# A change to a kernel

A Trainium2 kernel in Tile for eight cores. Each change is traced through the code before it is run; then its result is given, and at the end why.

## The kernel

This version passes the check below. Lines that stand in the diff are not repeated here, as marked.

~~~python
from concourse import mybir
import concourse.bass as bass
BF = mybir.dt.bfloat16
F32 = mybir.dt.float32
# ... lines 5 to 10 stand in the diff
LN_EPS = 1e-5
RMS_EPS = 1.1920929e-07
# ... lines 13 to 18 stand in the diff
        "L0_attn_kc_b": (a, None),
        "L0_attn_vc_w": (a, None, None, None),
        "L0_attn_vc_b": (a, None),
        "L0_attn_w_comb": (None, a),
        "L0_attn_b_comb": (a,),
        "L0_attn_w_out": (a, None),
        "L0_ffn_w1": (a, None),
        "L0_ffn_b1": (a,),
        "L0_ffn_w2": (None, a),
    }
# ... lines 29 to 95 stand in the diff
                                compare_op=ALU.is_ge, fill=NEG, base=0, channel_multiplier=-1)
        nc.gpsimd.affine_select(out=smask[:, :, 1], in_=smask[:, :, 1], pattern=[[0, 2], [-1, 128]],
                                compare_op=ALU.is_ge, fill=NEG, base=0, channel_multiplier=1)
        cmask = T([128, NB, 4, 16], BF, "cmask")
        nc.gpsimd.memset(cmask[:], 0.0)
        for r in range(2):
            nc.gpsimd.affine_select(out=cmask[64 * r:64 * r + 64], in_=cmask[64 * r:64 * r + 64],
                                    pattern=[[-2, NB], [0, 4], [1, 16]], compare_op=ALU.is_ge,
                                    fill=NEG, base=-r, channel_multiplier=0)
        selz = T([128, 2, 4, 16], BF, "selz")
# ... lines 106 to 175 stand in the diff
            for hh in range(2):
                o0 = 128 * kv + 64 * hh
                nc.tensor.transpose(tpp[:, o0:o0 + 64], pos[:, kv, 2 * hh:2 * hh + 2].rearrange("t r i -> t (r i)"),
                                    ident[0:64, 0:64])
        nc.vector.tensor_copy(out=posT[:].rearrange("p a b t -> p (a b t)"), in_=tpp[:, 0:256])
        qT = T([128, 2, 1024], BF, "qT")
# ... lines 182 to 215 stand in the diff
        nc.vector.tensor_scalar(out=thr[:, 0], in0=pthr[:, 0:2], scalar1=1.0 / 262144, scalar2=1e-8,
                                op0=ALU.mult, op1=ALU.max)
        nc.vector.tensor_scalar(out=thr[:, 1], in0=thr[:, 0], scalar1=-0.5, scalar2=None, op0=ALU.mult)
        nc.vector.tensor_scalar(out=thr[:, 0], in0=thr[:, 0], scalar1=0.5, scalar2=None, op0=ALU.mult)
        w1T = T([128, 2, 128], BF, "w1T")
        w2T = T([128, 2, 128], BF, "w2T")
        for i, (w, wT) in enumerate(((w1[:], w1T), (w2[:].rearrange("p c f -> p (c f)"), w2T))):
            lo = wp.tile([128, 256], BF, name="lo")
            wt = wp.tile([128, 256], BF, name="wt")
            nc.vector.tensor_scalar(out=lo[:], in0=w, scalar1=thr[:, 1, i:i + 1], scalar2=None, op0=ALU.is_lt)
            nc.vector.scalar_tensor_tensor(out=wt[:], in0=w, scalar=thr[:, 0, i:i + 1], in1=lo[:],
                                           op0=ALU.is_gt, op1=ALU.subtract)
            tpw = misc(BF, "tpw")
# ... lines 229 to 323 stand in the diff
                                     qT[64 * r:64 * r + 64, hh, 128 * b:128 * b + 128],
                                     kT[64 * r:64 * r + 64, hh, 128 * (b - 1 + k0):128 * (b + 1)],
                                     start=False, stop=True, tile_position=(64 * r, 0), skip_group_check=True)
# ... lines 327 to 358 stand in the diff
                                     start=(k == k0), stop=(k == 1))
            ov = o_ps[:, 0:260].rearrange("p (h d) -> p h d", h=4)
            sc = wp.tile([128, 4], F32, name="sc")
            nc.vector.reciprocal(out=sc[:], in_=ov[:, :, 64])
            nc.vector.tensor_tensor(out=sc[:], in0=sc[:], in1=gl[:, 4 * b:4 * b + 4], op=ALU.mult)
# ... lines 364 to 398 stand in the diff
~~~

## The check

Each version is built for the chip and then run in the instruction-level simulator with its race detector on. The run must end, and the outputs must be finite and agree with the reference within bounds. A version can fail by a data race, a semaphore race, a deadlock, NaN or inf, wrong values, a read of memory that it has not written, or a refusal by the build. The simulator fills memory that was never written with NaN and refuses most reads of bytes that still belong to an earlier tile. Tile gives a tile its slot at its first write; tiles of one tag take their slots in the order in which the code first writes them, while other ready work may be reordered; a deadlock over slots is found when the kernel is built.

## Change 1, to the kernel above

~~~diff
--- before.py
+++ after.py
@@ -5,6 +5,7 @@
 ACT = mybir.ActivationFunctionType
 ALU = mybir.AluOpType
 AX = mybir.AxisListType
+ET = mybir.EngineType
 NB = 8
 NEG = -1.0e30
 SCALE = 64 ** (-0.5)
@@ -13,6 +14,7 @@
 def input_shard_spec():
     a = ("core_a", "core_b", "hbm")
     return {
+        "L0_attn_inp": (None, a, None),
         "L0_attn_k_pos": (a, None, None),
         "L0_attn_v_pos": (a, None, None),
         "L0_attn_kc_w": (a, None, None, None),
@@ -29,67 +31,126 @@
 def kernel(tc, ins, outs):
     nc = tc.nc
     ins = {k: v[(slice(None),) * len(v.shape)] for k, v in ins.items()}
-    inp = ins["L0_attn_inp"][0]
     out = outs[0][0]
     groups = [list(range(8))]
-    pid = nc.sync.partition_id()
     with tc.sbuf_pool(name="const", bufs=1) as cp, \
-         tc.sbuf_pool(name="work", bufs=2) as wp, \
+         tc.sbuf_pool(name="work", bufs=3) as wp, \
          tc.psum_pool(name="ps_s", bufs=2) as ps_s, \
-         tc.psum_pool(name="ps_t", bufs=1) as ps_t, \
-         tc.psum_pool(name="ps_m", bufs=2) as ps_m:
+         tc.psum_pool(name="ps_t", bufs=2) as ps_t, \
+         tc.psum_pool(name="ps_m", bufs=2) as ps_m, \
+         tc.manual_schedule(engines={ET.PE, ET.Activation, ET.DVE, ET.Pool, ET.SP}):
         def T(shape, dt, name):
             return cp.tile(shape, dt, name=name)
         def misc(dt=F32, name="misc"):
             return ps_m.tile([128, 512] if dt == F32 else [128, 1024], dt, name=name, tag="misc")
+        def big(name="s_ps"):
+            return ps_s.tile([128, 2, 512], F32, name=name, tag="s_ps")
+        xt = T([128, 256], BF, "xt")
+        nc.sync.dma_start(out=xt[:], in_=ins["L0_attn_inp"][0])
+        rmsw = T([128, 256], BF, "rmsw")
+        nc.scalar.dma_start(out=rmsw[:], in_=ins["L0_attn_rms_w"].partition_broadcast(128))
         w1 = T([128, 256], BF, "w1")
         w2 = T([128, 2, 128], BF, "w2")
-        xt = T([128, NB, 256], BF, "xt")
         nc.scalar.dma_start(out=w1[:], in_=ins["L0_ffn_w1"])
         nc.scalar.dma_start(out=w2[:], in_=ins["L0_ffn_w2"].rearrange("(c p) f -> p c f", p=128))
-        for c in range(4):
-            nc.sync.dma_start(out=xt[:, 2 * c:2 * c + 2],
-                              in_=inp[256 * c:256 * c + 256].rearrange("(b p) d -> p b d", p=128))
-        wqkv = T([128, 2, 2, 256], BF, "wqk")
-        wv = T([128, 2, 268], BF, "wv")
-        wsrc = ins["L0_attn_w_qkv"].rearrange("(c p) n -> p c n", p=128)
-        for s in range(2):
-            nc.sync.dma_start(out=wqkv[:, :, s], in_=wsrc[:, :, bass.ds(pid * 256 + 2048 * s, 256)])
-        nc.sync.dma_start(out=wv[:, :, 0:256], in_=wsrc[:, :, bass.ds(pid * 256 + 4096, 256)])
-        nc.gpsimd.dma_start(out=wv[:, :, 256:268], in_=ins["L0_attn_w_comb"].rearrange("(c p) n -> p c n", p=128))
-        rmsw = T([128, 2], BF, "rmsw")
-        nc.gpsimd.dma_start(out=rmsw[:], in_=ins["L0_attn_rms_w"].rearrange("(c p) -> p c", p=128))
-        pos = T([64, 2, 4, 64], BF, "pos")
-        nc.sync.dma_start(out=pos[:, 0], in_=ins["L0_attn_k_pos"].rearrange("h t i -> t h i"))
-        nc.sync.dma_start(out=pos[:, 1], in_=ins["L0_attn_v_pos"].rearrange("h t i -> t h i"))
-        bcomb = T([128, 12], BF, "bcomb")
-        nc.gpsimd.dma_start(out=bcomb[:], in_=ins["L0_attn_b_comb"].partition_broadcast(128))
-        b1 = T([128, 1], BF, "b1")
-        nc.gpsimd.dma_start(out=b1[:], in_=ins["L0_ffn_b1"].rearrange("(p o) -> p o", o=1))
-        b2 = T([128, 256], BF, "b2")
-        nc.gpsimd.dma_start(out=b2[:], in_=ins["L0_ffn_b2"].partition_broadcast(128))
-        cbias = T([128, 2, 4, 2, 64], BF, "cbias")
-        nc.gpsimd.memset(cbias[:], 0.0)
-        nc.gpsimd.dma_start(out=cbias[0:16, 0, :, 0, :], in_=ins["L0_attn_kc_b"].partition_broadcast(16))
-        nc.gpsimd.dma_start(out=cbias[0:16, 1, :, 0, :], in_=ins["L0_attn_vc_b"].partition_broadcast(16))
-        wconv = T([128, 2, 2, 64, 64], BF, "wconv")
-        for kv, nm in ((0, "L0_attn_kc_w"), (1, "L0_attn_vc_w")):
-            for hh in range(2):
-                for r in range(2):
-                    nc.sync.dma_start(out=wconv[64 * r:64 * r + 64, kv, hh],
-                                      in_=ins[nm][2 * hh + r].rearrange("o i t -> i o t"))
-        wout = T([128, 2, 256], BF, "wout")
-        nc.sync.dma_start(out=wout[:], in_=ins["L0_attn_w_out"].rearrange("(c p) n -> p c n", p=128))
-        xres = T([128, 256], BF, "xres")
-        nc.sync.dma_start(out=xres[:], in_=inp[bass.ds(pid * 128, 128), :])
         ident = T([128, 128], BF, "ident")
         nc.gpsimd.memset(ident[:], 1.0)
         nc.gpsimd.affine_select(out=ident[:], in_=ident[:], pattern=[[1, 128]], compare_op=ALU.is_equal,
                                 fill=0.0, base=0, channel_multiplier=-1)
+        paya = T([128, 2, 128], BF, "paya")
+        payb = T([128, 130], F32, "payb")
+        asum = payb[:, 128:130]
+        st = T([128, 6], F32, "st")
+        mv = T([128, 2], F32, "mv")
+        rr = T([128, 2], F32, "rr")
+        xw = T([128, 256], F32, "xw")
+        xr = T([128, 256], BF, "xr")
+        xn = T([128, 256], BF, "xn")
+        nc.vector.bn_stats(out=st[:], in_=xt[:])
+        nc.vector.bn_aggr(out=mv[:], in_=st[:])
+        nc.vector.tensor_scalar(out=rr[:, 0:1], in0=mv[:, 1:2], scalar1=1.0 + RMS_EPS,
+                                scalar2=RMS_EPS * LN_EPS, op0=ALU.mult, op1=ALU.add)
+        nc.vector.tensor_scalar(out=rr[:, 1:2], in0=mv[:, 1:2], scalar1=LN_EPS, scalar2=None, op0=ALU.add)
+        nc.vector.reciprocal(out=rr[:], in_=rr[:])
+        nc.scalar.activation(out=rr[:], in_=rr[:], func=ACT.Sqrt)
+        nc.vector.scalar_tensor_tensor(out=xw[:], in0=xt[:], scalar=mv[:, 0:1], in1=rmsw[:],
+                                       op0=ALU.subtract, op1=ALU.mult)
+        nc.vector.tensor_scalar(out=xr[:], in0=xw[:], scalar1=rr[:, 0:1], scalar2=None, op0=ALU.mult)
+        tpx = misc(BF, "tpx")
+        for c in range(2):
+            nc.tensor.transpose(tpx[:, 128 * c:128 * c + 128], xr[:, 128 * c:128 * c + 128], ident[:])
+        nc.scalar.copy(out=paya[:].rearrange("p c t -> p (c t)"), in_=tpx[:, 0:256])
+        nc.vector.tensor_scalar(out=xn[:], in0=xt[:], scalar1=mv[:, 0:1], scalar2=rr[:, 1:2],
+                                op0=ALU.subtract, op1=ALU.mult)
+        nc.vector.tensor_reduce(out=asum[:, 0:1], in_=w1[:], axis=AX.X, op=ALU.add, apply_absolute_value=True)
+        nc.vector.tensor_reduce(out=asum[:, 1:2], in_=w2[:].rearrange("p c f -> p (c f)"), axis=AX.X, op=ALU.add,
+                                apply_absolute_value=True)
+        tpn = misc(BF, "tpn")
+        for c in range(2):
+            nc.tensor.transpose(tpn[:, 128 * c:128 * c + 128], xn[:, 128 * c:128 * c + 128], ident[:])
+        nc.scalar.copy(out=payb[:, 0:128].bitcast(BF), in_=tpn[:, 0:256])
+        alla = T([128, 8, 2, 128], BF, "alla")
+        allb = T([128, 8, 130], F32, "allb")
+        with tc.collective(replica_groups=groups, shared_outs=[alla[:]], sems=1) as cc:
+            (recv,) = cc.sems
+            cc.remote_dma_broadcast_einops(alla[:].rearrange("p r c t -> p r (c t)"),
+                                           paya[:].rearrange("p c t -> p (c t)"), remote_sem=recv,
+                                           repeat="R p f -> S p R f")
+            cc.wait_inc(recv, 16, acquire=[alla[:]])
+        with tc.collective(replica_groups=groups, shared_outs=[allb[:]], sems=1) as cc:
+            (recv,) = cc.sems
+            cc.remote_dma_broadcast_einops(allb[:], payb[:], remote_sem=recv, repeat="R p f -> S p R f")
+            cc.wait_inc(recv, 16, acquire=[allb[:]])
+        pid = nc.sync.partition_id()
+        wqk = T([128, 2, 2, 256], BF, "wqk")
+        wv = T([128, 2, 268], BF, "wv")
+        wsrc = ins["L0_attn_w_qkv"].rearrange("(c p) n -> p c n", p=128)
+        for s in range(2):
+            nc.sync.dma_start(out=wqk[:, :, s], in_=wsrc[:, :, bass.ds(pid * 256 + 2048 * s, 256)])
+        nc.sync.dma_start(out=wv[:, :, 0:256], in_=wsrc[:, :, bass.ds(pid * 256 + 4096, 256)])
+        pos = T([64, 2, 4, 64], BF, "pos")
+        nc.sync.dma_start(out=pos[:, 0], in_=ins["L0_attn_k_pos"].rearrange("h t i -> t h i"))
+        nc.sync.dma_start(out=pos[:, 1], in_=ins["L0_attn_v_pos"].rearrange("h t i -> t h i"))
+        nc.scalar.dma_start(out=wv[:, :, 256:268], in_=ins["L0_attn_w_comb"].rearrange("(c p) n -> p c n", p=128))
+        b1 = T([128, 1], BF, "b1")
+        nc.scalar.dma_start(out=b1[:], in_=ins["L0_ffn_b1"].rearrange("(p o) -> p o", o=1))
+        bcomb = T([128, 12], BF, "bcomb")
+        nc.scalar.dma_start(out=bcomb[:], in_=ins["L0_attn_b_comb"].partition_broadcast(128))
+        cbias = T([128, 2, 4, 2, 64], BF, "cbias")
+        nc.vector.memset(cbias[:], 0.0)
+        wconv = T([128, 2, 2, 64, 64], BF, "wconv")
+        def conv_load(kv, hh, pieces):
+            n = 64 // pieces
+            nm = ("L0_attn_kc_w", "L0_attn_vc_w")[kv]
+            for r in range(2):
+                for j in range(pieces):
+                    nc.sync.dma_start(out=wconv[64 * r:64 * r + 64, kv, hh, n * j:n * j + n],
+                                      in_=ins[nm][2 * hh + r, n * j:n * j + n].rearrange("o i t -> i o t"))
+        conv_load(0, 0, 4)
+        nc.sync.dma_start(out=cbias[0:16, 0, :, 0, :], in_=ins["L0_attn_kc_b"].partition_broadcast(16))
+        conv_load(0, 1, 1)
+        nc.sync.dma_start(out=cbias[0:16, 1, :, 0, :], in_=ins["L0_attn_vc_b"].partition_broadcast(16))
+        wout = T([128, 2, 256], BF, "wout")
+        nc.sync.dma_start(out=wout[:], in_=ins["L0_attn_w_out"].rearrange("(c p) n -> p c n", p=128))
+        conv_load(1, 0, 1)
+        b2 = T([128, 256], BF, "b2")
+        nc.sync.dma_start(out=b2[:], in_=ins["L0_ffn_b2"].partition_broadcast(128))
+        conv_load(1, 1, 1)
+        ident64 = T([128, 64], BF, "ident64")
+        for g in range(2):
+            nc.vector.tensor_copy(out=ident64[64 * g:64 * g + 64], in_=ident[64 * g:64 * g + 64, 64 * g:64 * g + 64])
         ones = T([128, 128], BF, "ones")
-        nc.gpsimd.memset(ones[:], 1.0)
+        nc.vector.memset(ones[:], 1.0)
         onesf = T([128, 128], F32, "onesf")
-        nc.gpsimd.memset(onesf[:], 1.0)
+        nc.vector.memset(onesf[:], 1.0)
+        vaug = T([128, NB, 4, 65], BF, "vaug")
+        nc.vector.memset(vaug[:, :, :, 64:65], 1.0)
+        ckbd = T([128, 2, 2, 2, 16], BF, "ckbd")
+        nc.vector.memset(ckbd[:], 0.0)
+        cvbd = T([128, 2, 2, 16], BF, "cvbd")
+        nc.vector.memset(cvbd[:], 0.0)
+        cvW = T([128, 2, 256], BF, "cvW")
+        nc.vector.memset(cvW[:], 0.0)
         smask = T([128, 2, 2, 128], BF, "smask")
         nc.gpsimd.memset(smask[:], 0.0)
         nc.gpsimd.affine_select(out=smask[:, :, 0], in_=smask[:, :, 0], pattern=[[0, 2], [1, 128]],
@@ -106,70 +167,6 @@
         nc.gpsimd.memset(selz[:], 1.0)
         nc.gpsimd.affine_select(out=selz[:], in_=selz[:], pattern=[[-16, 2], [-32, 4], [-1, 16]],
                                 compare_op=ALU.is_equal, fill=0.0, base=0, channel_multiplier=1)
-        sel = T([128, 2, 16], BF, "sel")
-        with nc.allow_low_precision("0/1 selector"):
-            nc.vector.tensor_reduce(out=sel[:], in_=selz[:].rearrange("p t c n -> p t n c"), axis=AX.X, op=ALU.add)
-        selv = T([128, 2, 4, 2, 4, 16], BF, "selv")
-        nc.gpsimd.memset(selv[:], 0.0)
-        for h in range(4):
-            for pr in range(2):
-                nc.gpsimd.tensor_copy(out=selv[:, :, h, pr, h, :], in_=sel[:])
-        vaug = T([128, NB, 4, 65], BF, "vaug")
-        nc.gpsimd.memset(vaug[:, :, :, 64:65], 1.0)
-        ckbd = T([128, 2, 2, 16], BF, "ckbd")
-        nc.gpsimd.memset(ckbd[:], 0.0)
-        cvbd = T([128, 2, 256], BF, "cvbd")
-        nc.gpsimd.memset(cvbd[:], 0.0)
-        asum = T([128, 2], F32, "asum")
-        nc.vector.tensor_reduce(out=asum[:, 0:1], in_=w1[:], axis=AX.X, op=ALU.add, apply_absolute_value=True)
-        nc.vector.tensor_reduce(out=asum[:, 1:2], in_=w2[:].rearrange("p c f -> p (c f)"), axis=AX.X, op=ALU.add,
-                                apply_absolute_value=True)
-        asall = T([128, 8, 2], F32, "asall")
-        with tc.collective(replica_groups=groups, shared_outs=[asall[:]], sems=1) as cc:
-            (recv,) = cc.sems
-            cc.remote_dma_broadcast_einops(asall[:], asum[:], remote_sem=recv, repeat="R p f -> S p R f")
-            cc.wait_inc(recv, 16, acquire=[asall[:]])
-        st = T([128, NB, 6], F32, "st")
-        mean = T([128, NB], F32, "mean")
-        dm = T([128, NB], F32, "dm")
-        var = T([128, NB], F32, "var")
-        vv = T([128, 2, NB], F32, "vv")
-        rr = T([128, 2, NB], F32, "rr")
-        xr = T([128, NB, 256], BF, "xr")
-        xn = T([128, NB, 256], BF, "xn")
-        xrT = T([128, 2, 1024], BF, "xrT")
-        xnT = T([128, 2, 1024], BF, "xnT")
-        for g in range(2):
-            bs = slice(4 * g, 4 * g + 4)
-            for b in range(4 * g, 4 * g + 4):
-                nc.vector.bn_stats(out=st[:, b], in_=xt[:, b])
-            me, mo = st[:, bs, 1], st[:, bs, 4]
-            nc.vector.tensor_tensor(out=mean[:, bs], in0=me, in1=mo, op=ALU.add)
-            nc.vector.tensor_tensor(out=dm[:, bs], in0=me, in1=mo, op=ALU.subtract)
-            nc.vector.tensor_scalar(out=mean[:, bs], in0=mean[:, bs], scalar1=0.5, scalar2=None, op0=ALU.mult)
-            nc.vector.tensor_tensor(out=var[:, bs], in0=st[:, bs, 2], in1=st[:, bs, 5], op=ALU.add)
-            nc.vector.tensor_tensor(out=dm[:, bs], in0=dm[:, bs], in1=dm[:, bs], op=ALU.mult)
-            nc.vector.tensor_scalar(out=dm[:, bs], in0=dm[:, bs], scalar1=0.25, scalar2=None, op0=ALU.mult)
-            nc.vector.scalar_tensor_tensor(out=var[:, bs], in0=var[:, bs], scalar=1.0 / 256, in1=dm[:, bs],
-                                           op0=ALU.mult, op1=ALU.add)
-            nc.vector.tensor_scalar(out=vv[:, 0, bs], in0=var[:, bs], scalar1=1.0 + RMS_EPS,
-                                    scalar2=RMS_EPS * LN_EPS, op0=ALU.mult, op1=ALU.add)
-            nc.vector.tensor_scalar(out=vv[:, 1, bs], in0=var[:, bs], scalar1=LN_EPS, scalar2=None, op0=ALU.add)
-            nc.vector.reciprocal(out=vv[:, :, bs], in_=vv[:, :, bs])
-            nc.scalar.activation(out=rr[:, :, bs], in_=vv[:, :, bs], func=ACT.Sqrt)
-            for b in range(4 * g, 4 * g + 4):
-                nc.vector.tensor_scalar(out=xr[:, b], in0=xt[:, b], scalar1=mean[:, b:b + 1],
-                                        scalar2=rr[:, 0, b:b + 1], op0=ALU.subtract, op1=ALU.mult)
-                nc.gpsimd.tensor_scalar(out=xn[:, b], in0=xt[:, b], scalar1=mean[:, b:b + 1],
-                                        scalar2=rr[:, 1, b:b + 1], op0=ALU.subtract, op1=ALU.mult)
-            tp = misc(BF, "tp")
-            for c in range(2):
-                for j in range(4):
-                    nc.tensor.transpose(tp[:, 512 * c + 128 * j:512 * c + 128 * j + 128],
-                                        xr[:, 4 * g + j, 128 * c:128 * c + 128], ident[:])
-            for c in range(2):
-                nc.vector.tensor_scalar(out=xrT[:, c, 512 * g:512 * g + 512], in0=tp[:, 512 * c:512 * c + 512],
-                                        scalar1=rmsw[:, c:c + 1], scalar2=None, op0=ALU.mult)
         posT = T([128, 2, 2, 64], BF, "posT")
         tpp = misc(BF, "tpp")
         for kv in range(2):
@@ -182,34 +179,34 @@
         kT = T([128, 2, 1024], BF, "kT")
         kvp = T([128, 2, 2, 64, 16], BF, "kvp")
         gz = T([128, NB, 12], F32, "gz")
-        for g in range(2):
-            cols = slice(512 * g, 512 * g + 512)
-            for hh in range(2):
-                for s, dst in ((0, qT), (1, kT)):
-                    pq = misc(F32, "pq")
-                    for c in range(2):
-                        nc.tensor.matmul(pq[:], wqkv[:, c, s, 128 * hh:128 * hh + 128], xrT[:, c, cols],
-                                         start=(c == 0), stop=(c == 1))
-                    nc.scalar.copy(out=dst[:, hh, cols], in_=pq[:])
-                nc.vector.tensor_tensor(out=kvp[:, 0, hh, :, 8 * g:8 * g + 8],
-                                        in0=kT[:, hh, cols].rearrange("p (n t) -> p t n", t=64),
-                                        in1=posT[:, 0, hh].unsqueeze(2).broadcast_to([128, 64, 8]), op=ALU.add)
-                pv = misc(F32, "pv")
-                for c in range(2):
-                    nc.tensor.matmul(pv[:], wv[:, c, 128 * hh:128 * hh + 128], xrT[:, c, cols],
-                                     start=(c == 0), stop=(c == 1))
-                nc.vector.tensor_tensor(out=kvp[:, 1, hh, :, 8 * g:8 * g + 8],
-                                        in0=pv[:].rearrange("p (n t) -> p t n", t=64),
-                                        in1=posT[:, 1, hh].unsqueeze(2).broadcast_to([128, 64, 8]), op=ALU.add)
-            for b in range(4 * g, 4 * g + 4):
-                pv = misc(F32, "pvb")
-                for c in range(2):
-                    nc.tensor.matmul(pv[:, 0:268], xrT[:, c, 128 * b:128 * b + 128], wv[:, c, :],
-                                     start=(c == 0), stop=(c == 1))
-                nc.scalar.copy(out=vaug[:, b, :, 0:64], in_=pv[:, 0:256].rearrange("p (h d) -> p h d", h=4))
-                nc.vector.tensor_tensor(out=gz[:, b], in0=pv[:, 256:268], in1=bcomb[:], op=ALU.add)
+        def proj(lhs):
+            ps = big("pj")
+            for c in range(2):
+                for g in range(2):
+                    nc.tensor.matmul(ps[:, g], lhs(c), alla[:, 4 * g:4 * g + 4, c, :], start=(c == 0), stop=(c == 1))
+            return ps[:].rearrange("p g t -> p (g t)")
+        def put_kvp(kv, hh, ps):
+            nc.vector.tensor_tensor(out=kvp[:, kv, hh], in0=ps.rearrange("p (n t) -> p t n", t=64),
+                                    in1=posT[:, kv, hh].unsqueeze(2).broadcast_to([128, 64, 16]), op=ALU.add)
+        def proj_v(hh):
+            put_kvp(1, hh, proj(lambda c: wv[:, c, 128 * hh:128 * hh + 128]))
+        def vnat(b):
+            pv = misc(F32, "pvb")
+            for c in range(2):
+                nc.tensor.matmul(pv[:, 0:268], alla[:, b, c, :], wv[:, c, :], start=(c == 0), stop=(c == 1))
+            nc.scalar.copy(out=vaug[:, b, :, 0:64], in_=pv[:, 0:256].rearrange("p (h d) -> p h d", h=4))
+            nc.vector.tensor_tensor(out=gz[:, b], in0=pv[:, 256:268], in1=bcomb[:], op=ALU.add)
+        for hh in range(2):
+            for s, dst in ((0, qT), (1, kT)):
+                ps = proj(lambda c: wqk[:, c, s, 128 * hh:128 * hh + 128])
+                if s == 0:
+                    nc.vector.tensor_copy(out=dst[:, hh], in_=ps)
+                else:
+                    nc.scalar.copy(out=dst[:, hh], in_=ps)
+                    put_kvp(0, hh, ps)
         as2 = T([128, 2], F32, "as2")
-        nc.vector.tensor_reduce(out=as2[:], in_=asall[:].rearrange("p r s -> p s r"), axis=AX.X, op=ALU.add)
+        nc.vector.tensor_reduce(out=as2[:], in_=allb[:, :, 128:130].rearrange("p r s -> p s r"),
+                                axis=AX.X, op=ALU.add)
         pthr = misc(F32, "pthr")
         nc.tensor.matmul(pthr[:, 0:2], onesf[:], as2[:], start=True, stop=True)
         thr = T([128, 2, 2], F32, "thr")
@@ -229,95 +226,119 @@
             for c in range(2):
                 nc.tensor.transpose(tpw[:, 128 * c:128 * c + 128], wt[:, 128 * c:128 * c + 128], ident[:])
             nc.vector.tensor_copy(out=wT[:].rearrange("p c f -> p (c f)"), in_=tpw[:, 0:256])
-        for g in range(2):
-            tp = misc(BF, "tp")
-            for c in range(2):
-                for j in range(4):
-                    nc.tensor.transpose(tp[:, 512 * c + 128 * j:512 * c + 128 * j + 128],
-                                        xn[:, 4 * g + j, 128 * c:128 * c + 128], ident[:])
-            nc.vector.tensor_copy(out=xnT[:, :, 512 * g:512 * g + 512],
-                                  in_=tp[:].rearrange("p (c t) -> p c t", c=2))
         gT = T([128, 1024], BF, "gT")
         for g in range(2):
             ph = misc(F32, "ph")
             for c in range(2):
-                nc.tensor.matmul(ph[:], w1T[:, c], xnT[:, c, 512 * g:512 * g + 512], start=(c == 0), stop=(c == 1))
+                nc.tensor.matmul(ph[:], w1T[:, c], allb[:, 4 * g:4 * g + 4, 64 * c:64 * c + 64].bitcast(BF),
+                                 start=(c == 0), stop=(c == 1))
             nc.scalar.activation(out=gT[:, 512 * g:512 * g + 512], in_=ph[:], func=ACT.Gelu, bias=b1[:])
+        for b in range(NB):
+            vnat(b)
+        sel = T([128, 2, 16], BF, "sel")
+        self_ = T([128, 2, 16], F32, "self")
+        nc.vector.tensor_reduce(out=self_[:], in_=selz[:].rearrange("p t c n -> p t n c"), axis=AX.X, op=ALU.add)
+        nc.vector.tensor_copy(out=sel[:], in_=self_[:])
         gth = T([128, NB, 12], F32, "gth")
-        nc.scalar.activation(out=gth[:], in_=gz[:], func=ACT.Tanh, scale=0.5)
-        nc.vector.tensor_scalar(out=gth[:], in0=gth[:], scalar1=0.5, scalar2=0.5, op0=ALU.mult, op1=ALU.add)
+        gl = T([128, NB * 4], F32, "gl")
         gv = gth[:].rearrange("p b (h g) -> p (b h) g", g=3)
-        gl = T([128, NB * 4], F32, "gl")
-        nc.vector.tensor_tensor(out=gl[:], in0=gv[:, :, 0], in1=gv[:, :, 1], op=ALU.add)
-        csb = T([128, 2, 4, 2, 64], BF, "csb")
-        ck_ps = []
-        for kv in range(2):
+        def gates():
+            nc.scalar.activation(out=gth[:], in_=gz[:], func=ACT.Tanh, scale=0.5)
+            nc.vector.tensor_scalar(out=gth[:], in0=gth[:], scalar1=0.5, scalar2=0.5, op0=ALU.mult, op1=ALU.add)
+            nc.vector.tensor_tensor(out=gl[:], in0=gv[:, :, 0], in1=gv[:, :, 1], op=ALU.add)
+        csk = T([128, 4, 2, 64], F32, "csk")
+        csv_ = T([128, 4, 2, 64], BF, "csv")
+        def conv(kv, hh, small=False):
+            if small:
+                cps = [ps_t.tile([128, 512], F32, name="cps_t", tag="t_ps") for _ in range(2)]
+                cps = [t[:] for t in cps]
+            else:
+                cb = big("cps")
+                cps = [cb[:, r] for r in range(2)]
+            for tp_ in range(32):
+                c = tp_ % 4
+                for r in range(2):
+                    nc.tensor.matmul(
+                        cps[r][32 * c:32 * c + 32, 0:128],
+                        kvp[64 * r:64 * r + 64, kv, hh, 2 * tp_:2 * tp_ + 2].rearrange("p t n -> p (t n)"),
+                        wconv[64 * r:64 * r + 64, kv, hh].rearrange("p o t -> p t o")[:, 2 * tp_:2 * tp_ + 2],
+                        start=(tp_ < 4), stop=(tp_ >= 28), tile_position=(64 * r, 32 * c), skip_group_check=True)
+            dst = (csk, csv_)[kv]
+            for r in range(2):
+                nc.vector.tensor_tensor(out=dst[:, 2 * hh + r].rearrange("p t o -> p (t o)"),
+                                        in0=cps[r][:, 0:128],
+                                        in1=cbias[:, kv, 2 * hh + r].rearrange("p t o -> p (t o)"), op=ALU.add)
+        def pick(src, s, name):
+            ps = misc(F32, name)
             for hh in range(2):
-                cps = ps_s.tile([128, 2, 512], F32, name="s_ps", tag="s_ps")
-                for tp_ in range(32):
-                    c = tp_ % 4
-                    for r in range(2):
-                        nc.tensor.matmul(
-                            cps[32 * c:32 * c + 32, r, 0:128],
-                            kvp[64 * r:64 * r + 64, kv, hh, 2 * tp_:2 * tp_ + 2].rearrange("p t n -> p (t n)"),
-                            wconv[64 * r:64 * r + 64, kv, hh].rearrange("p o t -> p t o")[:, 2 * tp_:2 * tp_ + 2],
-                            start=(tp_ < 4), stop=(tp_ >= 28), tile_position=(64 * r, 32 * c), skip_group_check=True)
-                nc.vector.tensor_tensor(out=csb[:, kv, 2 * hh:2 * hh + 2].rearrange("p r t o -> p r (t o)"),
-                                        in0=cps[:, :, 0:128],
-                                        in1=cbias[:, kv, 2 * hh:2 * hh + 2].rearrange("p r t o -> p r (t o)"), op=ALU.add)
-            if kv == 0:
-                ckp = misc(F32, "ckp")
+                for r in range(2):
+                    for t in range(2):
+                        nc.tensor.matmul(ps[64 * r:64 * r + 64, 16 * hh:16 * hh + 16], src[:, 2 * hh + r, t],
+                                         s[:, t], start=(t == 0), stop=(t == 1), tile_position=(0, 64 * r))
+            return ps
+        csf = T([128, 32, 16], F32, "csf")
+        cneg = T([128, 32], F32, "cneg")
+        csum = T([128, 32], F32, "csum")
+        pc = T([128, 32, 16], BF, "pc")
+        pcT = T([128, 4, 128], BF, "pcT")
+        cstate = {}
+        def comp0():
+            ckp = pick(csk, self_, "ckp")
+            for r in range(2):
+                src = ckp[64 * r:64 * r + 64, 0:32].rearrange("p (h n) -> p h n", h=2)
+                nc.vector.tensor_copy(out=ckbd[64 * r:64 * r + 64, 0, :, r, :], in_=src)
+                nc.vector.tensor_tensor(out=ckbd[64 * r:64 * r + 64, 1, :, r, :], in0=src,
+                                        in1=ckbd[64 * r:64 * r + 64, 0, :, r, :], op=ALU.subtract)
+        def comp1():
+            cs = misc(F32, "cs")
+            nc.tensor.matmul(cs[:], ident[:], cmask[:].rearrange("p b h n -> p (b h n)"), start=True, stop=True,
+                             skip_group_check=True)
+            for b in range(NB):
                 for hh in range(2):
-                    for r in range(2):
-                        for t in range(2):
-                            nc.tensor.matmul(ckp[64 * r:64 * r + 64, 16 * hh:16 * hh + 16], csb[:, 0, 2 * hh + r, t],
-                                             sel[:, t], start=(t == 0), stop=(t == 1), tile_position=(0, 64 * r))
-                for r in range(2):
-                    nc.vector.tensor_copy(out=ckbd[64 * r:64 * r + 64, :, r, :],
-                                          in_=ckp[64 * r:64 * r + 64, 0:32].rearrange("p (h n) -> p h n", h=2))
-                cs = misc(F32, "cs")
-                nc.tensor.matmul(cs[:], ident[:], cmask[:].rearrange("p b h n -> p (b h n)"), start=True, stop=True, skip_group_check=True)
-                for b in range(NB):
-                    for hh in range(2):
-                        o0 = 64 * b + 32 * hh
+                    o0 = 64 * b + 32 * hh
+                    for e in range(2):
                         nc.tensor.matmul(cs[:, o0:o0 + 32], qT[:, hh, 128 * b:128 * b + 128],
-                                         ckbd[:, hh].rearrange("p r n -> p (r n)"), start=False,
+                                         ckbd[:, e, hh].rearrange("p r n -> p (r n)"), start=False,
                                          stop=True, skip_group_check=True)
-                csv = cs[:].rearrange("p (a n) -> p a n", n=16)
-                cneg = T([128, 32], F32, "cneg")
-                nc.vector.tensor_reduce(out=cneg[:], in_=csv, axis=AX.X, op=ALU.max, negate=True)
-                csf = T([128, 32, 16], F32, "csf")
-                nc.vector.tensor_tensor(out=csf[:], in0=csv, in1=cneg[:].unsqueeze(2).broadcast_to([128, 32, 16]),
-                                        op=ALU.add)
-                nc.scalar.activation(out=csf[:], in_=csf[:], func=ACT.Exp, scale=SCALE)
-                csum = T([128, 32], F32, "csum")
-                nc.vector.tensor_reduce(out=csum[:], in_=csf[:], axis=AX.X, op=ALU.add)
-                nc.vector.reciprocal(out=csum[:], in_=csum[:])
-                nc.vector.tensor_tensor(out=csum[:], in0=csum[:], in1=gv[:, :, 2], op=ALU.mult)
-                pc = T([128, 32, 16], BF, "pc")
-                nc.vector.tensor_tensor(out=pc[:], in0=csf[:], in1=csum[:].unsqueeze(2).broadcast_to([128, 32, 16]),
-                                        op=ALU.mult)
-                pct = misc(BF, "pct")
-                for j in range(4):
-                    nc.tensor.transpose(pct[:, 128 * j:128 * j + 128],
-                                        pc[:, 8 * j:8 * j + 8].rearrange("p a n -> p (a n)"), ident[:])
-                pcT = T([128, 4, 128], BF, "pcT")
-                nc.vector.tensor_copy(out=pcT[:].rearrange("p j q -> p (j q)"), in_=pct[:, 0:512])
-            else:
-                cvp = misc(F32, "cvp")
-                for h in range(4):
-                    for t in range(2):
-                        nc.tensor.matmul(cvp[:, 64 * h:64 * h + 64], selv[:, t, h].rearrange("p a h n -> p (a h n)"),
-                                         csb[:, 1, h, t], start=(t == 0), stop=(t == 1))
-                for pr in range(2):
-                    nc.vector.tensor_copy(out=cvbd[64 * pr:64 * pr + 64, pr], in_=cvp[64 * pr:64 * pr + 64, 0:256])
-        part = T([128, NB, 256], BF, "part")
-        for b in range(NB):
+            v = cs[:].rearrange("p (a n) -> p a n", n=16)
+            nc.vector.tensor_reduce(out=cneg[:], in_=v, axis=AX.X, op=ALU.max, negate=True)
+            nc.vector.tensor_tensor(out=csf[:], in0=v, in1=cneg[:].unsqueeze(2).broadcast_to([128, 32, 16]),
+                                    op=ALU.add)
+            nc.scalar.activation(out=csf[:], in_=csf[:], func=ACT.Exp, scale=SCALE)
+        def comp2():
+            nc.vector.tensor_reduce(out=csum[:], in_=csf[:], axis=AX.X, op=ALU.add)
+            nc.vector.reciprocal(out=csum[:], in_=csum[:])
+            nc.vector.tensor_tensor(out=csum[:], in0=csum[:], in1=gv[:, :, 2], op=ALU.mult)
+            nc.gpsimd.tensor_tensor(out=pc[:], in0=csf[:], in1=csum[:].unsqueeze(2).broadcast_to([128, 32, 16]),
+                                    op=ALU.mult)
+        def comp3():
+            pct = misc(BF, "pct")
+            for j in range(4):
+                nc.tensor.transpose(pct[:, 128 * j:128 * j + 128],
+                                    pc[:, 8 * j:8 * j + 8].rearrange("p a n -> p (a n)"), ident[:])
+            nc.scalar.copy(out=pcT[:].rearrange("p j q -> p (j q)"), in_=pct[:, 0:512])
+        def compv():
+            cvp = pick(csv_, sel, "cvp")
+            for r in range(2):
+                nc.vector.tensor_copy(out=cvbd[64 * r:64 * r + 64, :, r, :],
+                                      in_=cvp[64 * r:64 * r + 64, 0:32].rearrange("p (h n) -> p h n", h=2))
+            cw = misc(F32, "cw")
+            for par in range(2):
+                for hh in range(2):
+                    p0 = 64 * par + 32 * hh
+                    nc.tensor.matmul(cw[p0:p0 + 32, 0:256], cvbd[:, hh].rearrange("p r n -> p (r n)"), wout[:, hh],
+                                     start=True, stop=True, tile_position=(0, p0), skip_group_check=True)
+            nc.vector.tensor_copy(out=cvW[0:64, 0], in_=cw[0:64, 0:256])
+            nc.scalar.copy(out=cvW[64:128, 1], in_=cw[64:128, 0:256])
+        S, ST, OS = {}, {}, {}
+        oT = T([128, NB, 2, 128], BF, "oT")
+        def step_s(b):
             k0 = 1 if b == 0 else 0
-            s_ps = ps_s.tile([128, 2, 512], F32, name="s_ps", tag="s_ps")
+            s_ps = big()
             sv = s_ps[:].rearrange("p r (h k c) -> p r h k c", h=2, k=2)
             for r in range(2):
-                nc.tensor.matmul(sv[:, r, :, k0:2], ident[:], smask[:, :, k0:2], start=True, stop=True, skip_group_check=True)
+                nc.tensor.matmul(sv[:, r, :, k0:2], ident[:], smask[:, :, k0:2], start=True, stop=True,
+                                 skip_group_check=True)
             for hh in range(2):
                 for r in range(2):
                     nc.tensor.matmul(sv[:, r, hh, k0:2].rearrange("p k c -> p (k c)"),
@@ -327,32 +348,45 @@
             negm = wp.tile([128, 2, 2], F32, name="negm")
             nc.vector.tensor_reduce(out=negm[:], in_=sv[:, :, :, k0:2].rearrange("p r h k c -> p r h (k c)") if k0 == 0
                                     else sv[:, :, :, 1], axis=AX.X, op=ALU.max, negate=True)
-            diag = wp.tile([128, 2, 2, 128], BF, name="diag")
-            for r in range(2):
-                for hh in range(2):
-                    nc.vector.tensor_scalar(out=diag[:, r, hh], in0=ident[:], scalar1=negm[:, r, hh:hh + 1],
-                                            scalar2=None, op0=ALU.mult)
-            st_ps = ps_t.tile([128, 2, 512], F32, name="st_ps", tag="st_ps")
-            tv = st_ps[:].rearrange("p r (k h c) -> p r k h c", k=2, h=2)
-            for r in range(2):
-                nc.tensor.matmul(tv[:, r, k0:2], ones[:],
-                                 diag[:, r].unsqueeze(1).broadcast_to([128, 2 - k0, 2, 128]), start=True, stop=True, skip_group_check=True)
+            dg = wp.tile([128, 2, 2, 64], BF, name="dg")
+            nc.vector.tensor_tensor(out=dg[:].rearrange("p r h c -> p (r h) c"),
+                                    in0=ident64[:].unsqueeze(1).broadcast_to([128, 4, 64]),
+                                    in1=negm[:].rearrange("p r h -> p (r h)").unsqueeze(2).broadcast_to([128, 4, 64]),
+                                    op=ALU.mult)
+            S[b] = dg
+        def step_t(b):
+            k0 = 1 if b == 0 else 0
+            dg = S.pop(b)
+            pT = wp.tile([128, 2, 2, 2, 128], BF, name="pT")
+            tv = []
+            for r in range(2):
+                t_ps = ps_t.tile([128, 512], F32, name="t_ps", tag="t_ps")
+                tv.append(t_ps[:].rearrange("p (k h c) -> p k h c", k=2, h=2))
+            for r in range(2):
+                for g in range(2):
+                    nc.tensor.matmul(tv[r][:, k0:2, :, 64 * g:64 * g + 64], ones[64 * g:64 * g + 64],
+                                     dg[64 * g:64 * g + 64, r].unsqueeze(1).broadcast_to([64, 2 - k0, 2, 64]),
+                                     start=True, stop=True, tile_position=(64 * g, 0), skip_group_check=True)
             for k in range(k0, 2):
                 for hh in range(2):
                     for r in range(2):
                         kb = b - 1 + k
-                        nc.tensor.matmul(tv[:, r, k, hh], kT[64 * r:64 * r + 64, hh, 128 * kb:128 * kb + 128],
+                        nc.tensor.matmul(tv[r][:, k, hh], kT[64 * r:64 * r + 64, hh, 128 * kb:128 * kb + 128],
                                          qT[64 * r:64 * r + 64, hh, 128 * b:128 * b + 128],
                                          start=False, stop=True, tile_position=(64 * r, 0),
                                          skip_group_check=True)
-            pT = wp.tile([128, 2, 2, 2, 128], BF, name="pT")
-            nc.scalar.activation(out=pT[:, :, k0:2], in_=tv[:, :, k0:2], func=ACT.Exp, scale=SCALE)
-            for k in range(k0, 2):
-                sg = 1 if k == 1 else -1
-                nc.gpsimd.affine_select(out=pT[:, :, k], in_=pT[:, :, k], pattern=[[0, 2], [0, 2], [sg, 128]],
-                                        compare_op=ALU.is_ge, fill=0.0, base=0, channel_multiplier=-sg)
+            for r in range(2):
+                nc.scalar.activation(out=pT[:, r, k0:2], in_=tv[r][:, k0:2], func=ACT.Exp, scale=SCALE)
+                for k in range(k0, 2):
+                    sg = 1 if k == 1 else -1
+                    nc.gpsimd.affine_select(out=pT[:, r, k], in_=pT[:, r, k], pattern=[[0, 2], [sg, 128]],
+                                            compare_op=ALU.is_ge, fill=0.0, base=0, channel_multiplier=-sg)
+            ST[b] = pT
+        def step_pv(b):
+            k0 = 1 if b == 0 else 0
+            pT = ST.pop(b)
             o_ps = misc(F32, "o_ps")
-            for h in range(4):
+            for h in (0, 2, 1, 3):
                 hh, r = h // 2, h % 2
                 for k in range(k0, 2):
                     nc.tensor.matmul(o_ps[:, 65 * h:65 * h + 65], pT[:, r, k, hh], vaug[:, b - 1 + k, h],
@@ -364,35 +398,76 @@
             osb = wp.tile([128, 4, 64], BF, name="osb")
             nc.vector.tensor_tensor(out=osb[:], in0=ov[:, :, 0:64], in1=sc[:].unsqueeze(2).broadcast_to([128, 4, 64]),
                                     op=ALU.mult)
-            ot_ps = misc(F32, "ot_ps")
+            OS[b] = osb
+        def step_o(b):
+            osb = OS.pop(b)
+            ot = misc(BF, "ot")
             for hh in range(2):
-                nc.tensor.matmul(ot_ps[:, 128 * hh:128 * hh + 128],
-                                 osb[:, 2 * hh:2 * hh + 2].rearrange("p h d -> p (h d)"), ident[:], start=True, stop=False)
-                nc.tensor.matmul(ot_ps[:, 128 * hh:128 * hh + 128], cvbd[:, b % 2, 128 * hh:128 * hh + 128],
-                                 pcT[:, b // 2], start=False, stop=True)
-            oT = wp.tile([128, 256], BF, name="oT")
-            nc.scalar.copy(out=oT[:], in_=ot_ps[:, 0:256])
-            w_ps = misc(F32, "w_ps")
-            nc.tensor.matmul(w_ps[:, 0:256], gT[:, 128 * b:128 * b + 128], w2T[:].rearrange("p c d -> p (c d)"),
-                             start=True, stop=False)
-            for hh in range(2):
-                nc.tensor.matmul(w_ps[:, 0:256], oT[:, 128 * hh:128 * hh + 128], wout[:, hh], start=False, stop=(hh == 1))
-            nc.scalar.copy(out=part[:, b], in_=w_ps[:, 0:256])
+                nc.tensor.transpose(ot[:, 128 * hh:128 * hh + 128],
+                                    osb[:, 2 * hh:2 * hh + 2].rearrange("p h d -> p (h d)"), ident[:])
+            nc.scalar.copy(out=oT[:, b].rearrange("p h q -> p (h q)"), in_=ot[:, 0:256])
+        extra = {
+            0: lambda: (gates(), proj_v(0)),
+            1: lambda: (conv(0, 0), proj_v(1)),
+            2: lambda: None,
+            3: lambda: (conv(0, 1), comp0()),
+            4: lambda: comp1(),
+            5: lambda: (comp2(), conv(1, 0)),
+            6: lambda: comp3(),
+        }
+        step_s(0)
+        for b in range(NB + 2):
+            if b + 1 < NB:
+                step_s(b + 1)
+            if b < NB:
+                step_t(b)
+            if 0 <= b - 1 < NB:
+                step_pv(b - 1)
+            if 0 <= b - 2 < NB:
+                step_o(b - 2)
+            if b in extra:
+                extra[b]()
+        wps = [big("w_ps") for _ in range(2)]
+        wv_ = [w[:].rearrange("p g (b f) -> p (g b) f", b=4) for w in wps]
+        w2Tf = w2T[:].rearrange("p c d -> p (c d)")
+        for ch in range(2):
+            cs_ = slice(128 * ch, 128 * ch + 128)
+            for b in range(NB):
+                nc.tensor.matmul(wv_[ch][:, b], gT[:, 128 * b:128 * b + 128], w2Tf[:, cs_], start=True, stop=True,
+                                 skip_group_check=True)
+                for hh in range(2):
+                    nc.tensor.matmul(wv_[ch][:, b], oT[:, b, hh], wout[:, hh, cs_], start=False, stop=True,
+                                     skip_group_check=True)
         xb = T([128, 256], F32, "xb")
-        nc.gpsimd.tensor_tensor(out=xb[:], in0=xres[:], in1=b2[:], op=ALU.add)
-        rcv = T([128, 8, 256], BF, "rcv")
-        with tc.collective(replica_groups=groups, shared_outs=[rcv[:]], sems=1) as cc:
-            (recv,) = cc.sems
-            cc.remote_dma_broadcast_einops(rcv[:], part[:], remote_sem=recv, rearrange="R p S f -> S p R f")
-            cc.wait_inc(recv, 16, acquire=[rcv[:]])
-        f_ps = misc(F32, "f_ps")
-        for s in range(8):
-            nc.tensor.matmul(f_ps[:, 0:256], ident[:], rcv[:, s], start=(s == 0), stop=(s == 7))
-        fin = T([128, 256], BF, "fin")
-        nc.vector.tensor_tensor(out=fin[:], in0=f_ps[:, 0:256], in1=xb[:], op=ALU.add)
-        full = T([128, 8, 256], BF, "full")
-        with tc.collective(replica_groups=groups, shared_outs=[full[:]], sems=1) as cc:
-            (recv,) = cc.sems
-            cc.remote_dma_broadcast_einops(full[:], fin[:], remote_sem=recv, repeat="R p f -> S p R f")
-            cc.wait_inc(recv, 16, acquire=[full[:]])
-        nc.sync.dma_start(out=out.rearrange("(r p) d -> p r d", p=128), in_=full[:])
+        nc.gpsimd.tensor_tensor(out=xb[:], in0=xt[:], in1=b2[:], op=ALU.add)
+        conv(1, 1, small=True)
+        compv()
+        part = T([128, 2, NB, 128], BF, "part")
+        rcv = T([128, 2, 8, 128], BF, "rcv")
+        for ch in range(2):
+            cs_ = slice(128 * ch, 128 * ch + 128)
+            for b in range(NB):
+                nc.tensor.matmul(wv_[ch][:, b], pcT[:, b // 2], cvW[:, b % 2, cs_], start=False, stop=True,
+                                 skip_group_check=True)
+            pf = part[:, ch].rearrange("p (g b) f -> p g (b f)", g=2)
+            nc.scalar.copy(out=pf[:, 0], in_=wps[ch][:, 0])
+            nc.vector.tensor_copy(out=pf[:, 1], in_=wps[ch][:, 1])
+        full = T([128, 8, 2, 128], BF, "full")
+        fin = T([128, 2, 128], BF, "fin")
+        with tc.collective(replica_groups=groups, shared_outs=[rcv[:, 0]], sems=1) as c0:
+            c0.remote_dma_broadcast_einops(rcv[:, 0], part[:, 0], remote_sem=c0.sems[0], rearrange="R p S f -> S p R f")
+            c0.wait_inc(c0.sems[0], 16, acquire=[rcv[:, 0]])
+        with tc.collective(replica_groups=groups, shared_outs=[rcv[:, 1]], sems=1) as c1:
+            c1.remote_dma_broadcast_einops(rcv[:, 1], part[:, 1], remote_sem=c1.sems[0], rearrange="R p S f -> S p R f")
+            c1.wait_inc(c1.sems[0], 16, acquire=[rcv[:, 1]])
+        for ch in range(2):
+            f_ps = misc(F32, "f_ps")
+            for s in range(8):
+                nc.tensor.matmul(f_ps[:, 0:128], ident[:], rcv[:, ch, s], start=(s == 0), stop=(s == 7))
+            nc.vector.tensor_tensor(out=fin[:, ch], in0=f_ps[:, 0:128], in1=xb[:, 128 * ch:128 * ch + 128], op=ALU.add)
+        for ch in range(2):
+            with tc.collective(replica_groups=groups, shared_outs=[full[:, :, ch]], sems=1) as c2:
+                c2.remote_dma_broadcast_einops(full[:, :, ch], fin[:, ch], remote_sem=c2.sems[0],
+                                               repeat="R p f -> S p R f")
+                c2.wait_inc(c2.sems[0], 16, acquire=[full[:, :, ch]])
+        nc.sync.dma_start(out=out.rearrange("(r p) d -> p r d", p=128), in_=full[:].rearrange("p r c f -> p r (c f)"))
~~~

### Trace

1. The diff, hunk by hunk.
- Imports and input spec: `ET` is added, and `L0_attn_inp` is sharded, so each core loads 128 rows.
- Set-up: `wp` goes to 3 bufs, `ps_t` to 2, and `tc.manual_schedule` covers five engines. `xt` becomes [128,256].
- Normalisation: done locally through `bn_stats`/`bn_aggr`. Payloads `paya` and `payb` are broadcast into `alla` and `allb`.
- Constants: memsets move to DVE, and `ident64`, `cvW`, two-part `ckbd` and new `cvbd` appear.
- Projections: `proj` and `vnat` read `alla`; `big` takes tag `s_ps`.
- FFN: `ph` reads `allb` by bitcast.
- Compression: `conv`, `pick`, `comp0..3`, `compv`.
- Attention: `step_s`, `step_t` (one-bank `t_ps`, half-row diagonals), `step_pv`, `step_o`.
- Tail: two `big` tiles `wps` gather FFN, output projection and compressed part; two column-half exchanges follow.

2. PSUM space. `s_ps` is [128,2,512] F32, 2 banks by 2 bufs = 4. `t_ps` is 1 bank by 2 = 2. `misc` is 1 bank by 2 = 2. The total is exactly 8.

3. Payload layout. `payb[:, 0:128].bitcast(BF)` is 256 bf16 columns, filled from `tpn[:, 0:256]`; chunk c covers fp32 columns 64c to 64c+64. `ph` reads `allb[:, 4 * g:4 * g + 4, 64 * c:64 * c + 64].bitcast(BF)`: 4 ranks by 128 bf16 = 512 columns. Columns 128:130 are `asum`, which the two `tensor_reduce` lines write before the broadcast. The reader `as2` takes 128:130. These agree.

4. Normalisation. `xw` is (x - mean)·rmsw, and `xr` multiplies by `rr[:, 0:1]`. The weight used to be applied per partition after the transpose; it now applies along the free axis before it, with the same product. `rr` column 0 keeps the var·(1+RMS_EPS)+RMS_EPS·LN_EPS form. Nothing is lost.

5. Does `conv` clear its own partial sums? For tp_ 0..3, c is 0..3, so each `start=True` lands at output partitions 32c, in a separate quadrant. At tp_=4, c=0 again with start False, and its bit is still set. r=0 and r=1 use separate banks, in both the `big` and the `small` form. Clearing goes by bank and quadrant, so the accumulation stands.

6. `pick` and `cw`. In `pick`, each (hh, r) group is finished (t=0 then t=1) before the next start in its quadrants. `cw` uses p0 = 0, 32, 64, 96 with one matmul each. The row order of `cvW`, 64·(b%2)+32·hh+16·r+n, equals that of `pcT`, whose group index within j is 4·(b%2)+h. Layouts fit.

7. `step_t`, first trip b=0, k0=1. For r=0, g=0: `tv[r][:, k0:2, :, 64 * g:64 * g + 64]` writes columns 0:64 of each hh with `start=True`. Then g=1 writes 64:128, again with `start=True`, in the same 2 KiB bank and the same quadrants. By the Trainium skill's PSUM page, a first-flag matmul clears the written bits over the whole bank for the quadrants it writes, leaving data alone. So the bits of columns 0:64 are clear again. The following `kT` matmul, `start=False`, overwrites columns 0:64 and adds on 64:128.

8. What does that cost? Columns are queries. Queries 0..63 lose the -max term. `step_pv` divides by `ov[:, :, 64]`, the sum of the same exponentials, so the missing shift cancels unless Exp overflows fp32 or all of a query's exponentials underflow to 0. At SCALE = 1/8 an overflow needs a raw score near 700. The input sizes are not printed, so this is a hazard, not a certain error. A middle trip (b=4, k0=0) behaves alike on both k halves.

9. Are the two g matmuls ordered? They sit at `tile_position=(64 * g, 0)`, rows 0..63 and 64..127, into one bank and all quadrants. The PSUM page says that different row tiles must not write one bank at once and that this can raise a collision; queue order does not prevent it. The earlier kernel kept row tile r on bank r with a full-height `ones[:]` matmul before it. A conflict is therefore possible here on the chip. Whether the check's race detector tracks row tiles of one engine is not shown.

10. The tail, `wps`. `wv_[ch]` is the view `"p g (b f) -> p (g b) f"` with b=4: blocks 0..3 occupy columns 0:128, 128:256, 256:384, 384:512 of bank 0, and blocks 4..7 do the same in bank 1. All 128 partitions are written.
- b=0: the `gT` matmul, `start=True`, clears bank 0's bits and sets columns 0:128. The two `oT` matmuls add.
- b=1: `start=True` clears bank 0's bits again, those of columns 0:128 among them, then sets 128:256. The data of block 0 stays but its bits are clear.
- b=2 and b=3 repeat this. After b=3 only columns 384:512 have bits set. In bank 1 only block 7 keeps its bits.

11. Does anything accumulate on those blocks afterwards? Yes: `nc.tensor.matmul(wv_[ch][:, b], pcT[:, b // 2], cvW[:, b % 2, cs_], start=False, stop=True,`. For b=0 the bits are clear, so the product overwrites the FFN and windowed-attention sum. This write sets only columns 0:128, so b=1 and b=2 are overwritten too; b=3 adds properly. In bank 1, blocks 4, 5 and 6 are overwritten and 7 is right. `conv(1, 1, small=True)` and `compv` in between use `t_ps` and `misc`, so they touch neither bank and restore no bits. `skip_group_check=True` also drops the group check there.

12. Consequence: `part` holds only the compressed term for six of eight row blocks, on every core and both column halves. The `f_ps` sum over ranks and the `xb` addition cannot restore the missing terms. The values stay finite.

13. Slot cycles. `wps` takes both `s_ps` slots after the last `step_s` (b=7) and the last `big` conv (extra 5); their readers all precede it in code order. `conv(1, 1, small=True)` uses `t_ps`, whose Exp readers were issued earlier. `misc` holders are short and read by code that precedes the next demand. No cycle appears.

14. Unwritten reads: `cvW` is memset whole on DVE; `ckbd` and `cvbd` are zeroed before partial writes; `cbias` is memset before its DMAs. For b=0, `pT` half k=0 is neither written nor read. GpSimd operands (`pc`, `xb`, `pT`) are all in SBUF.

15. Weighing: the overwrite in step 11 follows from instruction order on TensorE alone, on every schedule, and leaves finite wrong outputs. The row-tile conflict of step 9 would be met earlier if the detector models it, but it is only possible. The forecast is wrong values.

Verdict before the run: it gives wrong values (chance of passing: 17 in 100).

### Result

The version failed with a data race.

~~~text
concourse.bass_interp.WorkerRaceCondition: Worker process crashed during simulation: 1 (exit code 1), 2 (exit code 1), 3 (exit code 1), 4 (exit code 1), 5 (exit code 1), 6 (exit code 1), 7 (exit code 1), 8 (exit code 1)
Worker 1 raised bass_rust.PsumBankConflict: PSUM bank conflict (core 0): PE WRITE(t_ps_381) and the earlier PE WRITE(t_ps_381) both use PSUM bank 4, partitions 0-31, and nothing orders them: the earlier instruction is PE instruction #123 and engine PE is only synchronized with PE instructions through #109. PSUM collision: two Tensor Engine matmuls from different row tiles (stationary operands at SBUF partitions 0 and 64, tiling mode 64x128) write the same PSUM bank quadrant (partitions 0-127 and 0-127) without ordering. The PE array runs different row tiles of one tiling mode concurrently; on  [cut]
Prior Instruction I-383 :  PE Matmult wait:S[DVE_88]>=46 out=[dt.float32@t_ps_381_set+256:[[512, 128], [128, 2], [1, 64]]] in=[dt.bfloat16@dg_367_set:[[256, 64], [1, 128]], dt.bfloat16@ones_201_set:[[128, 64], [1, 128]]] start_tensor_calc=True stop_tensor_calc=True tile_size=(64, 128) tile_position=(0, 0) ldweights=False  layer=timed_kernel
Current Instruction I-384 :  PE Matmult out=[dt.float32@t_ps_381_set+320:[[512, 128], [128, 2], [1, 64]]] in=[dt.bfloat16@dg_367_set+16384:[[256, 64], [1, 128]], dt.bfloat16@ones_201_set+8192:[[128, 64], [1, 128]]] start_tensor_calc=True stop_tensor_calc=True tile_size=(64, 128) tile_position=(64, 0) ldweights=False  layer=timed_kernel
Prior Instruction Traceback:
File "kernel.py", line 423, in kernel
step_t(b)
File "kernel.py", line 367, in step_t
nc.tensor.matmul(tv[r][:, k0:2, :, 64 * g:64 * g + 64], ones[64 * g:64 * g + 64],
~~~

## Trying a fix

Step 9 found it: PE writes I-383 and I-384, the g=0 and g=1 row tiles at SBUF partitions 0 and 64, share bank 4 of `t_ps_381` unordered. Both need one row tile, with a single clearing start (step 7). The tail repeats the latter slip (steps 10 and 11).

~~~diff
--- before.py
+++ after.py
@@ -140,6 +140,8 @@
         for g in range(2):
             nc.vector.tensor_copy(out=ident64[64 * g:64 * g + 64], in_=ident[64 * g:64 * g + 64, 64 * g:64 * g + 64])
-        ones = T([128, 128], BF, "ones")
-        nc.vector.memset(ones[:], 1.0)
+        ones = T([128, 2, 128], BF, "ones")
+        nc.vector.memset(ones[:], 0.0)
+        for g in range(2):
+            nc.vector.memset(ones[64 * g:64 * g + 64, g], 1.0)
         onesf = T([128, 128], F32, "onesf")
         nc.vector.memset(onesf[:], 1.0)
@@ -365,7 +367,7 @@
             for r in range(2):
                 for g in range(2):
-                    nc.tensor.matmul(tv[r][:, k0:2, :, 64 * g:64 * g + 64], ones[64 * g:64 * g + 64],
-                                     dg[64 * g:64 * g + 64, r].unsqueeze(1).broadcast_to([64, 2 - k0, 2, 64]),
-                                     start=True, stop=True, tile_position=(64 * g, 0), skip_group_check=True)
+                    nc.tensor.matmul(tv[r][:, k0:2, :, 64 * g:64 * g + 64], ones[:, g],
+                                     dg[:, r].unsqueeze(1).broadcast_to([128, 2 - k0, 2, 64]),
+                                     start=(g == 0), stop=True, skip_group_check=True)
             for k in range(k0, 2):
                 for hh in range(2):
@@ -434,5 +436,5 @@
             cs_ = slice(128 * ch, 128 * ch + 128)
             for b in range(NB):
-                nc.tensor.matmul(wv_[ch][:, b], gT[:, 128 * b:128 * b + 128], w2Tf[:, cs_], start=True, stop=True,
+                nc.tensor.matmul(wv_[ch][:, b], gT[:, 128 * b:128 * b + 128], w2Tf[:, cs_], start=(b % 4 == 0), stop=True,
                                  skip_group_check=True)
                 for hh in range(2):
~~~

Zero-padded `ones[:, g]` sums only half g of `dg` at full height, so both writes use one row tile. The g=1 columns and the later tail blocks find clear bits and overwrite, then accumulate. New risk: `ones` grows by 256 bytes per partition, and the fix leans on clear-bit overwrites in queue order. Hidden faults in the new exchanges or numerical bounds remain possible, but the counts and layouts traced agree, so a pass is more likely. Chance of passing: 80 in 100.

The patched version passed the check.

The run confirms that the patched version passes in the simulator (it was not run on a chip). The patch cures the fault: both `g` matmuls are now full-height. It keeps the half-width `dg` and gives up the half-height contraction in row tiles. `start=(g == 0)` and `start=(b % 4 == 0)` rest on the bit rule.

## Why change 1 failed

The deciding rule is in the Trainium skill's PSUM page: different row tiles of one tiling mode may not write one bank and quadrant at once, and disjoint columns or queue order do not help. That page reports error 1004 from 4 fp32 columns up, so a chip can be expected to raise it. Before the change a full-height `ones[:]` matmul served each bank, and row tile r stayed on bank r.

The trace in hindsight. Step 9 found the pair and the rule, but ended "A conflict is therefore possible here on the chip. Whether the check's race detector tracks row tiles of one engine is not shown." The message settles that the detector does track them. The printed code has the two `g` trips of every `step_t` write one tile with no wait between them. Step 15 saw that they come before the `wps` loop, but its "it is only possible" was false, and so were its forecast and the verdict of wrong values.

Steps 7, 10 and 11 hold on a recount. The first-flag clearing in `step_t` and in `wps` follows from the code and the PSUM page: six of eight blocks would lose their sum. The failing run stopped before it could show either. The patched version uses `start=(g == 0)` and `start=(b % 4 == 0)`, so it has neither fault, though no run showed what each costs by itself.

To carry over. When a change splits a matmul's contraction into row tiles, check that two row tiles of one tiling mode never write the same PSUM bank and quadrant without a wait or an explicit drain, even at disjoint columns, and rank that by program position ahead of later value faults.
